# Finer start-up loading of the context and first weight unit, and a last output chunk shared between two engines

A Trainium2 kernel in raw Bass, reviewed for correctness before it was run.

## The reference

~~~python
import numpy as np
import jax
import jax.numpy as jnp
def _softmax(x, axis=-1):
    return jax.nn.softmax(x, axis=axis)
def _gelu(x):
    return jax.nn.gelu(x, approximate=True)
def _silu(x):
    return jax.nn.silu(x)
def _sigmoid(x):
    return jax.nn.sigmoid(x)
def _layernorm(x, axis=-1, eps=1e-05):
    m = jnp.mean(x, axis=axis, keepdims=True)
    v = jnp.var(x, axis=axis, keepdims=True)
    return (x - m) / jnp.sqrt(v + eps)
def _scatter_add(tgt, idx, src, axis=0):
    return tgt.at[idx].add(src)
def _segment_sum(src, seg, n):
    return jax.ops.segment_sum(src, seg, n)
kernel_name = 'mk_flamingo_gated_d1_seqx_r4_ab7b42'
def setup_inputs(seed: int=0):
    np.random.seed(seed)
    _w = jnp.asarray
    def _rec_inputs():
        import jax
        import jax.numpy as jnp
        _rk = jax.random.key(seed)
        x = -0.0003929 + 0.9999 * jax.random.normal(jax.random.fold_in(_rk, 1), (4, 512, 1024), jnp.float32)
        _lenS = 512 - jax.random.randint(jax.random.fold_in(_rk, 7), (4,), 0, max(1, 512 // 4) + 1, jnp.int32)
        _lenS2 = 64 - jax.random.randint(jax.random.fold_in(_rk, 8), (4,), 0, max(1, 64 // 4) + 1, jnp.int32)
        _ctx_4096P = jax.random.normal(jax.random.fold_in(_rk, 11), (4, 16, 1024), jnp.float32)
        _ctx_4096c = jax.random.dirichlet(jax.random.fold_in(_rk, 511), 0.3 * jnp.ones((16,), jnp.float32), (4, 64))
        _ctx_4096t = jnp.einsum('bsk,bkd->bsd', _ctx_4096c, _ctx_4096P)
        _ctx_4096t = _ctx_4096t * jax.lax.rsqrt(jnp.mean(jnp.square(_ctx_4096t)) + 1e-12) * 0.953939
        ctx_4096 = 2.81802e-05 + 1.00001 * (_ctx_4096t + 0.3 * jax.random.normal(jax.random.fold_in(_rk, 611), (4, 64, 1024), jnp.float32))
        _validS = jnp.arange(512)[None, :] < _lenS[:, None]
        _validS2 = jnp.arange(64)[None, :] < _lenS2[:, None]
        _causal = jnp.tril(jnp.ones((512, 512), dtype=bool))
        mask_BxSxS2_ff0 = jnp.where(jnp.ones((4, 512, 64), dtype=bool), 0.0, -1000000000.0).astype(jnp.float32)
        _g = jax.random.normal(jax.random.fold_in(_rk, 9001), (2, 1), jnp.float32)
        _g = jnp.sign(_g) * jnp.maximum(jnp.abs(_g), 1.0) + (_g == 0) * 1.0
        g_xattn = _g[0]
        g_ffn = _g[1]
        return (x, ctx_4096, mask_BxSxS2_ff0, g_xattn, g_ffn)
    x, ctx_4096, mask_BxSxS2_ff0, g_xattn, g_ffn = _rec_inputs()
    def _L0_xattn_setup():
        import jax, jax.numpy as jnp
        import numpy as np
        B, S, D = (4, 256, 1024)
        HQ, HKV, DK, DV = (32, 8, 128, 128)
        def apply_rope(x, positions):
            d = x.shape[-1]
            inv_freq = 1.0 / 10000.0 ** (jnp.arange(0, d, 2, dtype=jnp.float32) / d)
            ang = positions.astype(jnp.float32)[:, None] * inv_freq[None, :]
            cos = jnp.cos(ang)[None, None]
            sin = jnp.sin(ang)[None, None]
            x1, x2 = (x[..., :d // 2], x[..., d // 2:])
            return jnp.concatenate([x1 * cos - x2 * sin, x2 * cos + x1 * sin], axis=-1)
        key = jax.random.key(seed)
        ks = jax.random.split(key, 8)
        return {'query': jax.random.normal(ks[0], (B, S, D), jnp.float32), 'key': jax.random.normal(ks[1], (B, S, D), jnp.float32), 'value': jax.random.normal(ks[2], (B, S, D), jnp.float32), 'mask': jnp.zeros((B, S, S), jnp.float32), 'wq': jax.random.normal(ks[3], (D, HQ * DK), jnp.float32) * 0.02, 'wk': jax.random.normal(ks[4], (D, HKV * DK), jnp.float32) * 0.02, 'wv': jax.random.normal(ks[5], (D, HKV * DV), jnp.float32) * 0.02, 'wo': jax.random.normal(ks[6], (HQ * DV, D), jnp.float32) * 0.02, 'curr_seq_pos': 0}
    _L0_xattn_all = _L0_xattn_setup()
    _L0_xattn_in = {k: v for k, v in _L0_xattn_all.items() if k in ('wq', 'wk', 'wv', 'wo')}
    del _L0_xattn_all
    def _L0_ffn_setup():
        import jax, jax.numpy as jnp
        import numpy as np
        @jax.custom_vjp
        def ste_sign(w):
            return jnp.sign(w)
        def _ste_fwd(w):
            return (jnp.sign(w), w)
        def _ste_bwd(w, g):
            mask = ((w > -1) & (w < 1)).astype(g.dtype)
            return (g * mask,)
        ste_sign.defvjp(_ste_fwd, _ste_bwd)
        key = jax.random.key(seed)
        k = jax.random.split(key, 6)
        B, S, H, O, E = (4, 512, 1024, 1024, 8)
        return {'x': jax.random.normal(k[0], (B, S, H), dtype=jnp.float32), 'weight': jax.random.normal(k[1], (O, H), dtype=jnp.float32) * 0.02, 'bias': jax.random.normal(k[2], (O,), dtype=jnp.float32) * 0.02, 'gate_w': jax.random.normal(k[3], (E, H), dtype=jnp.float32) * 0.02, 'in_channel_scale': jax.random.normal(k[4], (E, H), dtype=jnp.float32), 'out_channel_scale': jax.random.normal(k[5], (E, O), dtype=jnp.float32)}
    _L0_ffn_all = _L0_ffn_setup()
    _L0_ffn_in = {k: v for k, v in _L0_ffn_all.items() if k in ('weight', 'bias', 'gate_w', 'in_channel_scale', 'out_channel_scale')}
    del _L0_ffn_all
    return {'x': x, 'ctx_4096': ctx_4096, 'mask_BxSxS2_ff0': mask_BxSxS2_ff0, 'g_xattn': g_xattn, 'g_ffn': g_ffn, 'L0_xattn_wq': _L0_xattn_in['wq'], 'L0_xattn_wk': _L0_xattn_in['wk'], 'L0_xattn_wv': _L0_xattn_in['wv'], 'L0_xattn_wo': _L0_xattn_in['wo'], 'L0_ffn_weight': _L0_ffn_in['weight'], 'L0_ffn_bias': _L0_ffn_in['bias'], 'L0_ffn_gate_w': _L0_ffn_in['gate_w'], 'L0_ffn_in_channel_scale': _L0_ffn_in['in_channel_scale'], 'L0_ffn_out_channel_scale': _L0_ffn_in['out_channel_scale']}
def reference(x, ctx_4096, mask_BxSxS2_ff0, g_xattn, g_ffn, L0_xattn_wq, L0_xattn_wk, L0_xattn_wv, L0_xattn_wo, L0_ffn_weight, L0_ffn_bias, L0_ffn_gate_w, L0_ffn_in_channel_scale, L0_ffn_out_channel_scale):
    import jax
    import jax.numpy as jnp
    def _L0_xattn_ref(query, key, value, mask, wq, wk, wv, wo, curr_seq_pos):
        import jax, jax.numpy as jnp
        import numpy as np
        B, S, D = (4, 256, 1024)
        HQ, HKV, DK, DV = (32, 8, 128, 128)
        def apply_rope(x, positions):
            d = x.shape[-1]
            inv_freq = 1.0 / 10000.0 ** (jnp.arange(0, d, 2, dtype=jnp.float32) / d)
            ang = positions.astype(jnp.float32)[:, None] * inv_freq[None, :]
            cos = jnp.cos(ang)[None, None]
            sin = jnp.sin(ang)[None, None]
            x1, x2 = (x[..., :d // 2], x[..., d // 2:])
            return jnp.concatenate([x1 * cos - x2 * sin, x2 * cos + x1 * sin], axis=-1)
        bs, sq, _ = query.shape
        sk = key.shape[1]
        n_groups = HQ // HKV
        q = (query @ wq).reshape(bs, sq, HQ, DK).transpose(0, 2, 1, 3)
        k = (key @ wk).reshape(bs, sk, HKV, DK)
        v = (value @ wv).reshape(bs, sk, HKV, DV)
        k = jnp.repeat(k, n_groups, axis=2).transpose(0, 2, 1, 3)
        v = jnp.repeat(v, n_groups, axis=2).transpose(0, 2, 1, 3)
        scale = jnp.sqrt(jnp.float32(DK))
        pos = curr_seq_pos + jnp.arange(sq)
        q = apply_rope(q, pos)
        k = apply_rope(k, curr_seq_pos + jnp.arange(sk))
        scores = jnp.einsum('bhqd,bhkd->bhqk', q, k) / scale
        m = jax.lax.dynamic_slice(mask, (0, curr_seq_pos, 0), (bs, sq, sk))
        attn = jax.nn.softmax(scores + m[:, None, :, :], axis=-1)
        out = jnp.einsum('bhqk,bhkd->bhqd', attn, v)
        out = out.transpose(0, 2, 1, 3).reshape(bs, sq, HQ * DV)
        return out @ wo
    def _L0_ffn_ref(x, weight, bias, gate_w, in_channel_scale, out_channel_scale):
        import jax, jax.numpy as jnp
        import numpy as np
        @jax.custom_vjp
        def ste_sign(w):
            return jnp.sign(w)
        def _ste_fwd(w):
            return (jnp.sign(w), w)
        def _ste_bwd(w, g):
            mask = ((w > -1) & (w < 1)).astype(g.dtype)
            return (g * mask,)
        ste_sign.defvjp(_ste_fwd, _ste_bwd)
        B, S, H = x.shape
        xf = x.reshape(-1, H)
        router_logits = xf @ gate_w.T
        routing = jax.nn.softmax(router_logits.astype(jnp.float32), axis=1).astype(x.dtype)
        in_scale = routing @ in_channel_scale
        out_scale = routing @ out_channel_scale
        wb = ste_sign(weight)
        out = xf * in_scale @ wb.T * out_scale + bias
        return out.reshape(B, S, -1)
    x = x + jnp.tanh(g_xattn[0]) * _L0_xattn_ref(_layernorm(x, axis=-1), ctx_4096, ctx_4096, mask_BxSxS2_ff0, L0_xattn_wq, L0_xattn_wk, L0_xattn_wv, L0_xattn_wo, 0)
    x = x + jnp.tanh(g_ffn[0]) * _L0_ffn_ref(_layernorm(x, axis=-1), L0_ffn_weight, L0_ffn_bias, L0_ffn_gate_w, L0_ffn_in_channel_scale, L0_ffn_out_channel_scale)
    return x
_drawn_inputs = setup_inputs
def setup_inputs(seed=0):
    import zlib
    import numpy as np
    out = dict(_drawn_inputs(seed))
    spreads = {}
    factors = {'L0_ffn_bias': 8.0}
    for name, (base, spread) in spreads.items():
        noise = np.random.default_rng([zlib.crc32(name.encode()), seed]).standard_normal(out[name].shape)
        drawn = base * np.exp(spread * noise) if base else spread * noise
        out[name] = jnp.asarray(drawn.astype(out[name].dtype))
    for name, factor in factors.items():
        out[name] = (out[name] * factor).astype(out[name].dtype)
    return out
~~~

## The kernel before

This version passed the check below.

Parts that the change does not touch are left out, as marked.

~~~python
from contextlib import ExitStack
from dataclasses import dataclass
import concourse.bass as bass
import numpy as np
from concourse import mybir
ALU = mybir.AluOpType
ACT = mybir.ActivationFunctionType
AX = mybir.AxisListType
F32 = mybir.dt.float32
F32R = mybir.dt.float32r
P = 128
B, S, D = 4, 512, 1024
SK = 64
HQ, HKV, DK = 32, 8, 128
E = 8
EPS = 1e-5
T = B * S
KT = D // P
HP = HQ // 2
HALF = DK // 2
TT = S // P
CTX = B * SK
GP = HKV // 2
NLN = T // P
PB = 2
NH = 2
CW = D // NH
BT = 256
NB = T // BT
WO_BUFS = 2
EARLY_P = 10
BLK = 32
NBLK = S // BLK
SOFTMAX_STEPS = 7
R = 4 * E
STRIP = 32
STRIPS = P // STRIP
# ... lines 38 to 56 left out
def prepare(nc, block, sems, a, scratch, x_hi, x_lo, w_raw, w_hi, w_lo, ident):
    NU = 2 * HKV
    UNITS = NU + 2
    KH = KT // 2
    XB = 3
    KEYS_AT, VALUES_AT = 6, HKV + 6
    with ExitStack() as ctx:
        def sb(name, shape, dt=F32):
            return ctx.enter_context(nc.sbuf_tensor(name, shape, dt))
        def sem(name):
            return sems.enter_context(nc.semaphore(name))
# ... lines 68 to 81 left out
        rstd = sb("rstd", [P, 2])
        mean_rstd = sb("mean_rstd", [P, 2])
        shift = sb("shift", [P, 2])
        minus_half = sb("minus_half", [P, 1])
        minus_one = sb("minus_one", [P, 1])
        kv_ps = [ctx.enter_context(nc.psum_tensor(f"kv_ps{i}", [P, 512], F32)) for i in range(4)]
        xt_ps = [ctx.enter_context(nc.psum_tensor(f"xt_ps{i}", [P, 4, P], F32)) for i in range(4)]
        ident_in = sem("ident_in")
        tables_in = sem("tables_in")
        ctx_in = [sem(f"ctx_in{h}") for h in range(2)]
        ctx_hi_ready = sem("ctx_hi_ready")
        ctx_lo_ready = sem("ctx_lo_ready")
        w_in = [sem(f"kw_in{i}") for i in range(4)]
        w_hi_ready = sem("kw_hi_ready")
        w_lo_ready = sem("kw_lo_ready")
        kv_done = sem("kv_done")
        k_read = sem("k_read")
        k_roped = sem("k_roped")
        k_stored = sem("k_stored")
# ... lines 101 to 110 left out
        shift_ready = sem("shift_ready")
        xn_ready = sem("xn_ready")
        xt_ready = sem("xt_ready")
        x_hi_ready = sem("x_hi_ready")
        x_lo_ready = sem("x_lo_ready")
        def raw(n):
            return w_raw[:, n % 2] if n % 4 < 2 else spare_raw[:, n % 2]
        def half(h):
            return slice(h * KH, (h + 1) * KH)
        def turn_tile(pe, i):
            if i == 0:
                pe.wait_ge(ident_in, 16)
            pe.wait_ge(xn_ready, i + 1)
            wait(pe, x_lo_ready, i - 1)
            for k in range(KT):
                last = pe.transpose(xt_ps[2 * (i % 2) + k // 4][:, k % 4, :],
                                    xn[:, i % 2, k * P:(k + 1) * P], ident[:])
            last.then_inc(xt_ready, 1)
        @block.sync
        def _(sp):
            def load_unit(n):
                if n >= 4:
                    sp.wait_ge(w_lo_ready, 2 * (n - 3))
                elif n >= 2:
                    sp.wait_ge(ctx_lo_ready, 2)
                sp.dma_start(raw(n), a["wkv"][n] if n < NU else a["wq"][0, n - NU]).then_inc(w_in[n % 4], 16)
            def store_keys(gp):
                sp.wait_ge(k_roped, gp + 1)
                for c in range(2):
                    sp.dma_start(scratch["keys"][c, gp * P:(gp + 1) * P, :], k_rot[:, 2 * c, :]).then_inc(k_stored, 16)
            def store_values(g):
                sp.wait_ge(v_lo_ready, g + 1)
                for c, part in enumerate((v_hi, v_lo)):
                    sp.dma_start(scratch["values"][c, g], part[:, g % 2].bitcast(F32)).then_inc(v_stored[g % 2], 16)
            for h in range(2):
                src = a["ctx_t"].rearrange("(k p) t -> p k t", p=P)[:, half(h)]
                sp.dma_start(ctx_raw[:, half(h)], src).then_inc(ctx_in[h], 16)
                load_unit(h)
            for i in range(XB):
                sp.dma_start(x_in[:, i], a["x"][i * P:(i + 1) * P, :]).then_inc(x_in_sem[i], 16)
            for n in range(2, UNITS):
                load_unit(n)
                if n >= KEYS_AT and n % 2 == 0 and (n - KEYS_AT) // 2 < GP:
                    store_keys((n - KEYS_AT) // 2)
                if n >= VALUES_AT:
                    store_values(n - VALUES_AT)
            for g in range(UNITS - VALUES_AT, HKV):
                store_values(g)
        @block.tensor
        def _(pe):
            for n in range(NU):
                if n < NU:
                    if n >= 4 + HKV:
                        pe.wait_ge(v_lo_ready, n - 4 - HKV + 1)
                    elif n >= 4:
                        pe.wait_ge(k_read, (n - 4) // 2 + 1)
                    for h in range(2):
                        if n == 0:
                            pe.wait_ge(ctx_hi_ready, h + 1)
                            pe.wait_ge(ctx_lo_ready, h + 1)
                        pe.wait_ge(w_hi_ready, 2 * n + h + 1)
                        pe.wait_ge(w_lo_ready, 2 * n + h + 1)
                        for k in range(h * KH, (h + 1) * KH):
                            last = three(pe, kv_ps[n % 4][:, 0:CTX], w_hi[:, n % 2, k, :], w_lo[:, n % 2, k, :],
                                         ctx_hi[:, k, :], ctx_lo[:, k, :], k == 0, k == KT - 1)
                        last.then_inc(kv_done, 1)
                if 1 <= n < NU:
                    turn_tile(pe, n - 1)
        @block.scalar
        def _(act):
            def split_unit(n):
                act.wait_ge(w_in[n % 4], 16 * (n // 4 + 1))
                for h in range(2):
                    wait(act, kv_done, 2 * (n - 2) + h + 1)
                    nc.scalar.copy(w_hi[:, n % 2, half(h)], raw(n)[:, half(h)]).then_inc(w_hi_ready, 1)
            def load_x(i):
                act.wait_ge(xn_ready, i - XB + 1)
                act.dma_start(x_in[:, i % XB], a["x"][i * P:(i + 1) * P, :]).then_inc(x_in_sem[i % XB], 16)
            def normalise(i):
                act.wait_ge(shift_ready, i + 1)
                wait(act, xt_ready, i - 1)
                nc.scalar.activation(xn[:, i % 2], x_in[:, i % XB], ACT.Identity, bias=shift[:, i % 2:i % 2 + 1],
                                     scale=rstd[:, i % 2:i % 2 + 1]).then_inc(xn_ready, 1)
            def value_high(g):
                act.wait_ge(kv_done, 2 * (g + HKV) + 2)
                wait(act, v_stored[g % 2], 32 * (g // 2))
                nc.scalar.copy(v_hi[:, g % 2], kv_ps[g % 4][:, 0:CTX]).then_inc(v_hi_ready, 1)
            def turned(i):
                act.wait_ge(xt_ready, i + 1)
                for j in range(2):
                    last = nc.scalar.copy(x_hi[:, 4 * j:4 * j + 4, i * P:(i + 1) * P], xt_ps[2 * (i % 2) + j][:])
                last.then_inc(x_hi_ready, 1)
            act.dma_start(ident[:], a["ident"]).then_inc(ident_in, 16)
            act.dma_start(cos_k[:], a["cos_k"]).then_inc(tables_in, 16)
            act.dma_start(sin_k[:], a["sin_k"]).then_inc(tables_in, 16)
            for h in range(2):
                act.wait_ge(ctx_in[h], 16)
                nc.scalar.copy(ctx_hi[:, half(h)], ctx_raw[:, half(h)]).then_inc(ctx_hi_ready, 1)
                if h == 0:
                    split_unit(0)
            for n in range(NU + 2):
                if n + 1 < UNITS:
                    split_unit(n + 1)
                if n < NLN:
                    normalise(n)
                if n + XB < NLN:
                    load_x(n + XB)
                if HKV <= n - 1 < NU:
                    value_high(n - 1 - HKV)
# ... lines 220 to 222 left out
        def _(pool):
            def reciprocal_deviation(i):
                at = (slice(None), slice(i % 2, i % 2 + 1))
                pool.wait_ge(var_ready, i + 1)
                wait(pool, xn_ready, i - 1)
                nc.gpsimd.tensor_tensor(rstd[at], var_eps[at], minus_half[:], ALU.pow).then_inc(rstd_ready, 1)
                pool.wait_ge(rstd_ready, i + 1)
                nc.gpsimd.tensor_tensor(mean_rstd[at], mean_var[:, i % 2, 0:1], rstd[at], ALU.mult).then_inc(mean_rstd_ready, 1)
                pool.wait_ge(mean_rstd_ready, i + 1)
                nc.gpsimd.tensor_tensor(shift[at], mean_rstd[at], minus_one[:], ALU.mult).then_inc(shift_ready, 1)
            nc.gpsimd.memset(minus_half[:], -0.5)
            nc.gpsimd.memset(minus_one[:], -1.0).then_inc(constants_ready, 1)
            pool.wait_ge(constants_ready, 1)
            for n in range(UNITS):
                for h in range(2):
                    pool.wait_ge(w_hi_ready, 2 * n + h + 1)
                    nc.gpsimd.tensor_tensor(w_lo[:, n % 2, half(h)], raw(n)[:, half(h)], w_hi[:, n % 2, half(h)].bitcast(F32),
                                            ALU.subtract).then_inc(w_lo_ready, 1)
# ... lines 241 to 245 left out
        def _(dve):
            def statistics(i):
# ... lines 248 to 255 left out
                nc.vector.tensor_scalar(var_eps[:, i % 2:i % 2 + 1], mean_var[:, i % 2, 1:2], EPS, None,
                                        ALU.add).then_inc(var_ready, 1)
            def rotate(gp):
                k1, k2 = kv_ps[(2 * gp) % 4][:, 0:CTX], kv_ps[(2 * gp + 1) % 4][:, 0:CTX]
                dve.wait_ge(kv_done, 2 * (2 * gp + 2))
                wait(dve, k_stored, 32 * gp)
                nc.vector.tensor_tensor(k_rot[:, 0], k1, cos_k[:], ALU.mult)
                nc.vector.tensor_tensor(k_rot[:, 1], k2, sin_k[:], ALU.mult)
                nc.vector.tensor_tensor(k_rot[:, 2], k2, cos_k[:], ALU.mult)
                nc.vector.tensor_tensor(k_rot[:, 3], k1, sin_k[:], ALU.mult).then_inc(k_read, 1)
                dve.wait_ge(k_read, gp + 1)
                nc.vector.tensor_tensor(k_rot[:, 0], k_rot[:, 0], k_rot[:, 1], ALU.subtract)
                nc.vector.tensor_tensor(k_rot[:, 2], k_rot[:, 2], k_rot[:, 3], ALU.add).then_inc(k_roped, 1)
            def value_low(g):
                dve.wait_ge(v_hi_ready, g + 1)
                wait(dve, v_stored[g % 2], 32 * (g // 2))
                nc.vector.tensor_tensor(v_lo[:, g % 2], kv_ps[g % 4][:, 0:CTX], v_hi[:, g % 2].bitcast(F32),
                                        ALU.subtract).then_inc(v_lo_ready, 1)
            def turned_low(i):
                dve.wait_ge(x_hi_ready, i + 1)
                for j in range(2):
                    at = (slice(None), slice(4 * j, 4 * j + 4), slice(i * P, (i + 1) * P))
                    last = nc.vector.tensor_tensor(x_lo[at], xt_ps[2 * (i % 2) + j][:], x_hi[at].bitcast(F32), ALU.subtract)
                last.then_inc(x_lo_ready, 1)
            for h in range(2):
                dve.wait_ge(ctx_hi_ready, h + 1)
                nc.vector.tensor_tensor(ctx_lo[:, half(h)], ctx_raw[:, half(h)], ctx_hi[:, half(h)].bitcast(F32),
                                        ALU.subtract).then_inc(ctx_lo_ready, 1)
            statistics(0)
            dve.wait_ge(tables_in, 32)
            for n in range(NU + 2):
                if n + 1 < NLN:
                    statistics(n + 1)
                if 0 <= n - 1 < HKV and (n - 1) % 2 == 1:
                    rotate((n - 1) // 2)
                if HKV <= n - 1 < NU:
# ... lines 292 to 298 left out
def attend_and_finish(nc, block, prepared, a, scratch, until_heads, x_hi, x_lo, w_raw, w_hi, w_lo, ident, out):
    VW_BUFS = 4
    NACC = TT
    PAIRS = B // PB
    ROUNDS = PAIRS * NH
    PHASES = ROUNDS * PB
    LAST = PHASES - 1
    SHORT_VW = {4: 0, 8: 1, 12: 2}
    FIRST_WO = {5: 11, 6: 12, 7: 13, 8: 14, 9: 15, 11: 16, 12: 17, 14: 18, 15: 19}
    LONG_WO = {0: 8, 1: 9, 2: 10, 3: 11, 4: 12, 5: 13, 6: 14, 7: 15, 8: 16, 9: 17, 11: 18, 13: 19}
    SHORT_WO = {4: 20, 8: 21, 12: 22, 14: 23}
    THREE_PLACES = 22
    P_LAG = 4
    NT = BT // P
    NC = NT * 2
    HW = D // 2
    NW = 4
    STEPS = NC * KT
    STEPS_G = 2 * B
    HEAD_STEPS = HKV * STEPS_G
    LAST_G = HKV - 1
    with ExitStack() as ctx:
        def sem(name):
            return ctx.enter_context(nc.semaphore(name))
        with ExitStack() as heads:
            def sb(name, shape, dt=F32):
                return heads.enter_context(nc.sbuf_tensor(name, shape, dt))
# ... lines 326 to 346 left out
        def sb(name, shape, dt=F32):
            return ctx.enter_context(nc.sbuf_tensor(name, shape, dt))
        banks = [ctx.enter_context(nc.psum_tensor(f"bank{i}", [P, 512], F32)) for i in range(8)]
# ... lines 350 to 363 left out
        def pieces(stack, name, plain=()):
            found = [{}, {}]
            for part in range(2):
                for at in reversed(range(2 * KT)):
                    dtype = F32 if (at, part) in plain else F32R
                    found[part][at] = stack.enter_context(nc.sbuf_tensor(f"{name}_{part}_{at}", [P, PB * S], dtype, side="right"))
# ... lines 370 to 374 left out
        with ExitStack() as project:
            in_project = pieces(project, "project")
        def half_piece(at, part, half):
            return in_project[part][at][:, half * S:(half + 1) * S]
        p_hi, p_lo = ([half_piece(early(3 + n // 2), part, n % 2) if n < EARLY_P else p_left[:, n - EARLY_P, part] for n in range(HP)]
# ... lines 380 to 407 left out
        in_feed = pieces(ctx, "feed", plain)
        def piece(at, part):
            return in_feed[part][at][:]
        def by_channel(at):
            return [piece(at, part).rearrange("p (k t) -> p k t", t=BT) for part in range(2)]
        x1n = [piece(early(0), t) for t in range(NT)]
# ... lines 414 to 561 left out
                slot(2 * g + 1, 1)
            for i in range(NB - 2, NB + 1):
                slot(i, i % 2)
        def vw_bank(k, h):
            return vw_ps[k % 2 if k >= HP else 0][h]
        def wk(i, m):
            return (wk_first if isinstance(i, int) and i == 0 else wk_later)[m]
        def of_m(pieces, m):
            return pieces[m // 2][:, 2 * (m % 2):2 * (m % 2) + 2, :]
        def x1_loads(i):
            return 16 * (i // 2 + 1)
        @block.sync
        def _(sp):
            def load_w(hp, c):
                if isinstance(hp, int) and hp == 1:
                    sp.wait_ge(prepared.w_lo_ready, 2 * (2 * HKV + 1 + c))
                wait(sp, w_lo_ready, 2 * (hp - 2) + c + 1)
                sp.dma_start(w_raw[:, c], a["wq"][bass.ds(hp, 1), c].rearrange("o p k n -> p (o k) n")).then_inc(w_in[c], 16)
            def load_keys(g):
                wait(sp, key_lo_ready, 2 * g)
                for c in range(2):
                    for h in range(2):
                        src = scratch["keys"][c].rearrange("(g f) t -> g f t", f=HALF)[bass.ds(g, 1)]
                        sp.dma_start(key_raw[h * HALF:(h + 1) * HALF, c],
                                     src.rearrange("o f (b s) -> (o f) b s", b=B)).then_inc(key_in, 16)
            def store_probs(g, j):
                u, i = STEPS_G * g + j, j % 2
# ... lines 589 to 594 left out
            def load_values(pair):
                for i in range(2):
                    sp.wait_ge(prepared.v_stored[i], 32 * HKV // 2)
                for n, part in enumerate((vt_hi, vt_lo)):
                    src = scratch["values"][n].rearrange("g p t -> p g t")[:, :, pair * P:(pair + 1) * P]
                    sp.dma_start(part[pair].bitcast(F32), src).then_inc(vt_in[pair], 16)
            def load_probs(phase, hp):
                batch, _ = batch_and_half(phase)
# ... lines 603 to 650 left out
            def first_block(hp):
# ... lines 652 to 660 left out
                load_signs(hp)
            sp.wait_ge(prepared.kv_done, 2 * 2 * HKV)
            sp.dma_start(cos_q[:], a["cos_q"]).then_inc(consts_in, 16)
            sp.dma_start(sin_q[:], a["sin_q"]).then_inc(consts_in, 16)
# ... lines 665 to 720 left out
            def load(i, j):
                sp.wait_ge(x1n_ready, i - 1)
                sp.wait_ge(x1b_ready, i - 1)
                sp.dma_start(x1[j], rows_block(scratch["x1"], i)).then_inc(x1_in[j], 16)
            def slot(i, j):
                if has(i, -2):
                    load(i + 2, j)
                if has(i, 1):
                    for c in range(NC):
                        sp.wait_ge(y_ready, NC * (i - 1) + c + 1)
                        dst = out.rearrange("(i n p) (h w) -> i n h p w", p=P, n=NT, h=2)[bass.ds(i - 1, 1), c // 2, c % 2]
                        sp.dma_start(dst.rearrange("o p w -> (o p) w"), y[:, c]).then_inc(y_stored[c], 16)
            load(2, 0)
            sp.wait_ge(x1_stored, 16 * PHASES)
            over_blocks(sp, slot)
            for c in range(NC):
                sp.wait_ge(y_stored[c], 16 * NB)
        @block.tensor
        def _(pe):
            def queries(g, j, c, ks):
# ... lines 741 to 743 left out
                if isinstance(g, int) and g == 0 and ks[0] == 0 and j < B:
                    if j == 0:
                        pe.wait_ge(prepared.w_hi_ready, 2 * (2 * HKV + 1 + c))
                        pe.wait_ge(prepared.w_lo_ready, 2 * (2 * HKV + 1 + c))
                    pe.wait_ge(prepared.v_lo_ready, min(HKV, HKV - 3 + 2 * j + c))
                    pe.wait_ge(prepared.x_lo_ready, max(TT * (j + 1), NLN - 1 if j == 1 else 0))
                if b == 0 and ks[0] == 0:
                    wait(pe, w_hi_ready, 2 * (hp - 1) + c + 1)
                    wait(pe, w_lo_ready, 2 * (hp - 1) + c + 1)
                if c == 0 and ks[0] == 0:
# ... lines 754 to 825 left out
            def products(i, j, steps):
                for step in steps:
                    c, k = step // KT, step % KT
                    t, h = c // 2, c % 2
                    if k == 0:
                        wait(pe, os_copied, NC * i + c)
                        pe.matmul(o_ps[:], r_stack_t[:, j, t * P:(t + 1) * P], scale_stack[1][:, h * HW:(h + 1) * HW],
                                  start=True, stop=True).then_inc(os_done, 1)
                        wait(pe, y_part_ready, NC * i + c - 1)
                    if c == 0 and k % 2 == 0:
                        pe.wait_ge(xs_lo_ready, NW * i + k // 2 + 1)
# ... lines 837 to 956 left out
        def _(act):
# ... lines 958 to 1005 left out
            def split_wo(k, h):
# ... lines 1007 to 1010 left out
                wait(act, vw_done, u - 2 * WO_BUFS + 1)
                nc.scalar.copy(wo_hi[:, k % WO_BUFS, h], wo_raw_half(k, h)).then_inc(wo_hi_ready, 1)
            def split_vw(k, h):
                rnd, hp = k // HP, k % HP
                rows_of = slice(h * SK, (h + 1) * SK)
                act.wait_ge(vw_done, 2 * k + h + 1)
                if k >= VW_BUFS:
                    act.wait_ge(av_done, place((k - VW_BUFS) // HP * PB, (k - VW_BUFS) % HP) + 1)
                nc.scalar.copy(vw_first_hi[k % VW_BUFS][rows_of], vw_bank(k, h)[0:SK, :]).then_inc(vw_hi_ready, 1)
                if rnd >= 1:
                    act.wait_ge(av_done, place((rnd - 1) * PB + 1, hp) + 1)
                nc.scalar.copy(vw_kept_hi[hp][rows_of], vw_bank(k, h)[SK:P, :]).then_inc(vw_hi_ready, 1)
            def sign(k):
                act.wait_ge(sign_raw_in[k % 2], 16 * (k // 2 + 1))
# ... lines 1025 to 1028 left out
            def store_sign(k):
                act.wait_ge(sign_ready, k + 1)
                act.dma_start(scratch["signs"][k], rows[:, k % 2]).then_inc(sign_stored[k % 2], 16)
            def signs(at):
                if at == 0:
                    all_stored(act)
# ... lines 1035 to 1042 left out
            def copy_out_scales(i, c):
                act.wait_ge(os_done, NC * i + c + 1)
                wait(act, y_part_ready, NC * i + c - 1)
                nc.scalar.copy(out_scale[:, c % 2], o_ps[:]).then_inc(os_copied, 1)
            def normalise(i, j, t):
                if t == 0:
# ... lines 1049 to 1053 left out
            def turned(i, m):
                act.wait_ge(tb_done, NW * i + m + 1)
                nc.scalar.copy(of_m(x1n_t, m), wk(i, m)[:].rearrange("p (k t) -> p k t", k=2)).then_inc(x1n_t_ready, 1)
            def copy_logits(i):
                act.wait_ge(logits_done, i + 1)
                wait(act, lt_done, i)
                if isinstance(i, int) and i == 0:
                    act.wait_ge(wo_lo_ready, 2 * ROUNDS * HP)
                nc.scalar.copy(logits_t, r_ps[:, 0:BT]).then_inc(logits_copied, 1)
            def routing_exp(i):
                act.wait_ge(r_shift_ready, i + 1)
                nc.scalar.activation(r_exp, routing[:], ACT.Exp).then_inc(r_exp_ready, 1)
            def copy_routing(i, j):
                act.wait_ge(rt_done, i + 1)
                wait(act, os_done, NC * (i - 1))
                nc.scalar.copy(r_stack_t[:, j, :], r_ps[:, 0:BT]).then_inc(r_stack_t_ready, 1)
            def high(i, j, m):
                act.wait_ge(xs_ready, NW * i + m + 1)
                nc.scalar.copy(of_m(xs_hi[j], m), of_m(xs, m)).then_inc(xs_hi_ready, 1)
            def first_block(hp):
                if hp == 0:
# ... lines 1075 to 1137 left out
            def slot(i, j):
# ... lines 1139 to 1154 left out
                if has(i, 0):
                    wait(act, f_done, NC * (i - 1))
                    high(i, j, 0)
                    high(i, j, 1)
# ... lines 1159 to 1165 left out
        def _(pool):
            def split_w(hp, c):
                pool.wait_ge(w_hi_ready, 2 * (hp - 1) + c + 1)
                nc.gpsimd.tensor_tensor(w_lo[:, c], w_raw[:, c], w_hi[:, c].bitcast(F32), ALU.subtract).then_inc(w_lo_ready, 1)
            def query_low(g, j):
                u = STEPS_G * g + j
# ... lines 1172 to 1175 left out
            def turned_low(g, j):
                u, i = STEPS_G * g + j, j % 2
                pool.wait_ge(pt_hi_ready, u + 1)
                wait(pool, pt_stored[i], 32 * (4 * g + j // 2))
                nc.gpsimd.tensor_tensor(pt_lo[:, i], pt[:], pt_hi[:, i].bitcast(F32), ALU.subtract).then_inc(pt_lo_ready, 1)
            def over_sums(g, j):
                u = STEPS_G * g + j
                pool.wait_ge(inv_ready, u + 1)
                wait(pool, pt_ready, u)
                nc.gpsimd.tensor_tensor(probs[:], shifted[:], row_inv[:].unsqueeze(2).to_broadcast([P, NBLK, BLK]),
                                        ALU.mult).then_inc(probs_ready, 1)
            def step(g, j):
                hp = 2 * g + j // B
# ... lines 1189 to 1208 left out
            def deviation(i):
                pool.wait_ge(var_ready, i + 1)
                wait(pool, x1n_ready, i)
                nc.gpsimd.tensor_tensor(rstd[:], var_eps[:], minus_half[:], ALU.pow).then_inc(rstd_ready, 1)
                pool.wait_ge(rstd_ready, i + 1)
                nc.gpsimd.tensor_tensor(shift[:], mean_var[:, :, 0], rstd[:], ALU.mult).then_inc(mean_scaled, 1)
                pool.wait_ge(mean_scaled, i + 1)
                nc.gpsimd.tensor_tensor(shift[:], shift[:], minus_one[:], ALU.mult).then_inc(shift_ready, 1)
            def with_bias(i, j):
                wait(pool, y_ready, NC * (i - 1))
                pool.wait_ge(x1_in[j], x1_loads(i))
                for t in range(NT):
                    done = nc.gpsimd.tensor_tensor(x1b[j][t], x1[j][:, t], bias, ALU.add)
                done.then_inc(x1b_ready, 1)
            def add(i, j, c):
                t, h = c // 2, c % 2
                pool.wait_ge(y_part_ready, NC * i + c + 1)
                pool.wait_ge(x1b_ready, i + 1)
                wait(pool, y_stored[c], 16 * i)
                nc.gpsimd.tensor_tensor(y[:, c], y_part[:, c % 2], x1b[j][t][:, h * HW:(h + 1) * HW], ALU.add).then_inc(y_ready, 1)
            def split_low(k, h):
                i = k % WO_BUFS
                pool.wait_ge(wo_hi_ready, 2 * k + h + 1)
                nc.gpsimd.tensor_tensor(wo_lo[:, i, h], wo_raw_half(k, h), wo_hi[:, i, h].bitcast(F32), ALU.subtract).then_inc(wo_lo_ready, 1)
            over_key_heads(pool, step)
            split_low(1, 0)
            split_low(1, 1)
            query_low(LAST_G, STEPS_G - 1)
            for k in range(2, ROUNDS * HP):
# ... lines 1238 to 1247 left out
                elif k == 2 * HP:
                    all_stored(pool)
                    nc.gpsimd.memset(minus_one[:], -1.0)
                    nc.gpsimd.memset(minus_half[:], -0.5).then_inc(half_ready, 1)
            pool.wait_ge(half_ready, 1)
            deviation(0)
# ... lines 1254 to 1271 left out
        def _(dve):
# ... lines 1273 to 1277 left out
            def rotate(g, j):
# ... lines 1279 to 1281 left out
                nc.vector.tensor_tensor(rope_ps[:], q1, cos_q[:], ALU.mult)
                nc.vector.tensor_tensor(prod[:], q2, sin_q[:], ALU.mult).then_inc(prod_ready, 1)
                dve.wait_ge(prod_ready, 2 * u + 1)
                wait(dve, q_lo_ready, 2 * u - 1)
                nc.vector.tensor_tensor(rot[:, 0], rope_ps[:], prod[:], ALU.subtract).then_inc(rot_ready, 1)
                dve.wait_ge(rot_ready, 2 * u + 1)
                nc.vector.tensor_tensor(prod[:], q1, sin_q[:], ALU.mult)
                nc.vector.tensor_tensor(rope_ps[:], q2, cos_q[:], ALU.mult).then_inc(prod_ready, 1)
                dve.wait_ge(prod_ready, 2 * u + 2)
                wait(dve, q_lo_ready, 2 * u)
                nc.vector.tensor_tensor(rot[:, 1], rope_ps[:], prod[:], ALU.add).then_inc(rot_ready, 1)
            def add_mask(g, j):
                if isinstance(g, int) and g == 0 and j == 0:
                    dve.wait_ge(mask_in, 16)
                dve.wait_ge(st_done, STEPS_G * g + j + 1)
                nc.vector.tensor_tensor(masked[:, j % 2], st_ps[:], mask[:, j % B], ALU.add).then_inc(masked_ready, 1)
            def turn_scores(g, j):
                u = STEPS_G * g + j
# ... lines 1300 to 1321 left out
            def sums(g, j):
                u = STEPS_G * g + j
                part = part_ps_late if after_heads(g, j, 5) else part_ps
                dve.wait_ge(exps_ready, u + 1)
                nc.vector.tensor_reduce(part_sum[:], shifted[:], AX.X, ALU.add).then_inc(softmax_step, 1)
                dve.wait_ge(softmax_step, SOFTMAX_STEPS * u + 5)
                nc.vector.tensor_copy(part[:, 1], part_sum[:]).then_inc(softmax_step, 1)
                dve.wait_ge(softmax_step, SOFTMAX_STEPS * u + 6)
                both_halves(row_sum, part_sum, part[:, 1], ALU.add).then_inc(softmax_step, 1)
                dve.wait_ge(softmax_step, SOFTMAX_STEPS * u + 7)
                wait(dve, probs_ready, u)
# ... lines 1333 to 1358 left out
            def rows_done(phase, t):
# ... lines 1360 to 1363 left out
                nc.vector.scalar_tensor_tensor(out=x_q[:, t], in0=acc_ps[t][:], scalar=tanh_x[:, 0:1], in1=x_q[:, t],
                                               op0=ALU.mult, op1=ALU.add).then_inc(x1_ready, 1)
            def statistics(i, j):
                dve.wait_ge(x1_in[j], x1_loads(i))
# ... lines 1368 to 1375 left out
            def mean_variance(i):
# ... lines 1377 to 1379 left out
                dve.wait_ge(mean_ready, i + 1)
                nc.vector.tensor_scalar(var_eps[:], mean_var[:, :, 1], EPS, None, ALU.add).then_inc(var_ready, 1)
            def shifted_logits(i):
                dve.wait_ge(lt_done, i + 1)
# ... lines 1384 to 1387 left out
            def stacked_routing(i):
                dve.wait_ge(r_exp_ready, i + 1)
                nc.vector.tensor_reduce(r_sum[:], r_exp, AX.X, ALU.add).then_inc(r_sum_ready, 1)
                dve.wait_ge(r_sum_ready, i + 1)
                nc.vector.reciprocal(r_inv[:], r_sum[:]).then_inc(r_inv_ready, 1)
                dve.wait_ge(r_inv_ready, i + 1)
                nc.vector.tensor_tensor(r_probs, r_exp, r_inv[:].unsqueeze(2).to_broadcast([P, NT, E]),
                                        ALU.mult).then_inc(routing_ready, 1)
                dve.wait_ge(routing_ready, i + 1)
                wait(dve, rt_done, i)
# ... lines 1398 to 1407 left out
            def scaled_input(i, m):
                dve.wait_ge(is_done, NW * i + m + 1)
                wait(dve, xs_lo_ready, NW * (i - 1) + m + 1)
                nc.vector.tensor_tensor(of_m(xs, m), wk(i, m)[:].rearrange("p (k t) -> p k t", k=2), of_m(x1n_t, m), ALU.mult).then_inc(xs_ready, 1)
            def low(i, j, m):
                dve.wait_ge(xs_hi_ready, NW * i + m + 1)
                nc.vector.tensor_tensor(of_m(xs_lo[j], m), of_m(xs, m), of_m(xs_hi[j], m).bitcast(F32), ALU.subtract).then_inc(xs_lo_ready, 1)
            def scaled(i, c):
                dve.wait_ge(f_done, NC * i + c + 1)
                dve.wait_ge(os_copied, NC * i + c + 1)
                wait(dve, y_ready, NC * i + c - 1)
                nc.vector.tensor_tensor(y_part[:, c % 2], f_ps[c % 2][:], out_scale[:, c % 2], ALU.mult).then_inc(y_part_ready, 1)
            def first_block(hp):
                if hp == 0:
                    slot_free(dve, -1)
                    for n in range(2):
                        done = nc.vector.memset(scale_stack[n].bitcast(F32), 0.0)
                    done.then_inc(zeroed, 1)
                elif hp == 2:
                    slot_free(dve, 1)
                    nc.vector.memset(r_stack_t.bitcast(F32), 0.0).then_inc(zeroed, 1)
                elif hp == 3:
                    dve.wait_ge(scales_in, 16 * (STRIPS + 1))
                    dve.wait_ge(small_in, 48)
                    nc.vector.tensor_scalar(scale_raw[1][0:R], scale_raw[1][0:R], tanh_f[0:R, 0:1], None, ALU.mult).then_inc(scales_step, 1)
                    dve.wait_ge(scales_step, 1)
                    dve.wait_ge(zeroed, 1)
# ... lines 1435 to 1448 left out
                elif hp == 7:
                    dve.wait_ge(bias_in, 16)
                    nc.vector.tensor_scalar(bias, bias, tanh_f[:, 0:1], None, ALU.mult).then_inc(bias_ready, 1)
                    statistics(1, 1)
                elif hp == 8:
# ... lines 1454 to 1467 left out
            def rows_of_phase(phase):
# ... lines 1469 to 1471 left out
                for t in range(NACC):
                    rows_done(phase, t)
            dve.wait_ge(prepared.kv_done, 2 * 2 * HKV)
            for part in (key_hi, key_lo):
                done = nc.vector.memset(part[:].bitcast(F32), 0.0)
# ... lines 1477 to 1539 left out
                        if m >= 1:
                            low(i, j, m - 1)
                if has(i, 1):
                    scaled(i - 1, 2)
                if has(i, 0):
                    low(i, j, NW - 1)
                if has(i, 1):
                    scaled(i - 1, 3)
            over_blocks(dve, slot)
_OUT = ((B, S, D), "float32")
def build(nc, a, out):
    scratch = {
        "keys": nc.dram_tensor("keys_scratch", (2, HKV * HALF, CTX), F32, kind="Internal").ap(),
        "values": nc.dram_tensor("values_scratch", (2, HKV, P, CTX), F32, kind="Internal").ap(),
        "probs": nc.dram_tensor("probs_scratch", (2, HP, P, T), F32, kind="Internal").ap(),
        "signs": nc.dram_tensor("signs_scratch", (KT, P, D), F32, kind="Internal").ap(),
        "x1": nc.dram_tensor("x1_scratch", (T, D), F32, kind="Internal").ap(),
    }
    with ExitStack() as kept:
        ident = kept.enter_context(nc.sbuf_tensor("ident", [P, P], F32))
        w_raw = kept.enter_context(nc.sbuf_tensor("w_raw", [P, 2, KT, P], F32))
        kept.enter_context(nc.sbuf_tensor("edge", [P, 24], F32, side="right"))
        w_hi, w_lo = (kept.enter_context(nc.sbuf_tensor(name, [P, 2, KT, P], F32R, side="right")) for name in ("w_hi", "w_lo"))
        with ExitStack() as until_heads:
            x_hi, x_lo = (until_heads.enter_context(nc.sbuf_tensor(name, [P, KT, T], F32R, side="right")) for name in ("x_hi", "x_lo"))
# ... lines 1565 to 1567 left out
def constants():
# ... lines 1569 to 1574 left out
    return {
        "minus_if_lo": np.tile(-(row // E % 2 == 1).astype(np.float32)[:, None], (STRIPS, 1)), "strip_sum": np.tile(np.eye(STRIP, E, dtype=np.float32), (STRIPS, 1)),
        "ident": np.eye(P, dtype=np.float32), "cos_q": cos, "sin_q": sin,
        "cos_k": np.tile(cos[:, :SK] * scale, (1, B)), "sin_k": np.tile(sin[:, :SK] * scale, (1, B)),
    }
def laid_out(x, ctx_4096, mask_BxSxS2_ff0, g_xattn, g_ffn, L0_xattn_wq, L0_xattn_wk, L0_xattn_wv, L0_xattn_wo,
# ... lines 1581 to 1584 left out
    return {
        "x": n(x).reshape(T, D),
        "ctx_t": n(ctx_4096).reshape(CTX, D).T,
        "mask": np.tile(n(mask_BxSxS2_ff0).transpose(2, 0, 1), (2, 1, 1)),
# ... lines 1589 to 1595 left out
        "scales": np.stack([np.tile(n(s), (4, 1)) for s in (L0_ffn_in_channel_scale, L0_ffn_out_channel_scale)], 1),
    }
def kernel(**inputs):
# ... lines 1599 to 1602 left out
    for name, value in (laid_out(**inputs) | constants()).items():
        value = np.ascontiguousarray(value)
        arrays[f"in_{name}"] = value
        aps[name] = nc.dram_tensor(f"in_{name}", value.shape, mybir.dt.from_np(value.dtype), kind="ExternalInput").ap()
    out = nc.dram_tensor("out_y", (T, D), F32, kind="ExternalOutput").ap()
# ... lines 1608 to 1611 left out
~~~

## The change

The start of the kernel loads the context in three pieces and the first weight unit in two, interleaved on the sync queue, so that splitting and the first matmuls begin sooner. The idle first rounds of `w_in[2]` and `w_in[3]` carry the extra arrivals, and `arrivals(n)` accounts for them. At the end, the last chunk of the last block is halved: GpSimd adds the bias-plus-residual for the first 256 columns while VectorE scales and adds the other 256. This shortens the tail before the final store.

~~~diff
--- before.py
+++ after.py
@@ -87,9 +87,9 @@
         kv_ps = [ctx.enter_context(nc.psum_tensor(f"kv_ps{i}", [P, 512], F32)) for i in range(4)]
         xt_ps = [ctx.enter_context(nc.psum_tensor(f"xt_ps{i}", [P, 4, P], F32)) for i in range(4)]
         ident_in = sem("ident_in")
         tables_in = sem("tables_in")
-        ctx_in = [sem(f"ctx_in{h}") for h in range(2)]
+        ctx_in = [sem(f"ctx_in{q}") for q in range(2)]
         ctx_hi_ready = sem("ctx_hi_ready")
         ctx_lo_ready = sem("ctx_lo_ready")
         w_in = [sem(f"kw_in{i}") for i in range(4)]
         w_hi_ready = sem("kw_hi_ready")
@@ -116,8 +116,12 @@
         def raw(n):
             return w_raw[:, n % 2] if n % 4 < 2 else spare_raw[:, n % 2]
         def half(h):
             return slice(h * KH, (h + 1) * KH)
+        def third(q):
+            return slice(2 * q, 2 * q + 2) if q < 2 else half(1)
+        def arrivals(n):
+            return 16 * (n // 4 + 1 + (n % 4 >= 2))
         def turn_tile(pe, i):
             if i == 0:
                 pe.wait_ge(ident_in, 16)
             pe.wait_ge(xn_ready, i + 1)
@@ -131,9 +135,9 @@
             def load_unit(n):
                 if n >= 4:
                     sp.wait_ge(w_lo_ready, 2 * (n - 3))
                 elif n >= 2:
-                    sp.wait_ge(ctx_lo_ready, 2)
+                    sp.wait_ge(ctx_lo_ready, 3)
                 sp.dma_start(raw(n), a["wkv"][n] if n < NU else a["wq"][0, n - NU]).then_inc(w_in[n % 4], 16)
             def store_keys(gp):
                 sp.wait_ge(k_roped, gp + 1)
                 for c in range(2):
@@ -141,12 +145,15 @@
             def store_values(g):
                 sp.wait_ge(v_lo_ready, g + 1)
                 for c, part in enumerate((v_hi, v_lo)):
                     sp.dma_start(scratch["values"][c, g], part[:, g % 2].bitcast(F32)).then_inc(v_stored[g % 2], 16)
-            for h in range(2):
-                src = a["ctx_t"].rearrange("(k p) t -> p k t", p=P)[:, half(h)]
-                sp.dma_start(ctx_raw[:, half(h)], src).then_inc(ctx_in[h], 16)
-                load_unit(h)
+            ctx_src = a["ctx_t"].rearrange("(k p) t -> p k t", p=P)
+            sp.dma_start(ctx_raw[:, third(0)], ctx_src[:, third(0)]).then_inc(ctx_in[0], 16)
+            sp.dma_start(raw(0)[:, half(0)], a["wkv"][0][:, half(0)]).then_inc(w_in[2], 16)
+            sp.dma_start(ctx_raw[:, third(1)], ctx_src[:, third(1)]).then_inc(ctx_in[1], 16)
+            sp.dma_start(raw(0)[:, half(1)], a["wkv"][0][:, half(1)]).then_inc(w_in[0], 16)
+            sp.dma_start(ctx_raw[:, third(2)], ctx_src[:, third(2)]).then_inc(w_in[3], 16)
+            load_unit(1)
             for i in range(XB):
                 sp.dma_start(x_in[:, i], a["x"][i * P:(i + 1) * P, :]).then_inc(x_in_sem[i], 16)
             for n in range(2, UNITS):
                 load_unit(n)
@@ -164,26 +171,30 @@
                         pe.wait_ge(v_lo_ready, n - 4 - HKV + 1)
                     elif n >= 4:
                         pe.wait_ge(k_read, (n - 4) // 2 + 1)
                     for h in range(2):
-                        if n == 0:
-                            pe.wait_ge(ctx_hi_ready, h + 1)
-                            pe.wait_ge(ctx_lo_ready, h + 1)
                         pe.wait_ge(w_hi_ready, 2 * n + h + 1)
                         pe.wait_ge(w_lo_ready, 2 * n + h + 1)
                         for k in range(h * KH, (h + 1) * KH):
+                            if n == 0 and k in (0, 2, 4):
+                                pe.wait_ge(ctx_hi_ready, k // 2 + 1)
+                                pe.wait_ge(ctx_lo_ready, k // 2 + 1)
                             last = three(pe, kv_ps[n % 4][:, 0:CTX], w_hi[:, n % 2, k, :], w_lo[:, n % 2, k, :],
                                          ctx_hi[:, k, :], ctx_lo[:, k, :], k == 0, k == KT - 1)
                         last.then_inc(kv_done, 1)
                 if 1 <= n < NU:
                     turn_tile(pe, n - 1)
         @block.scalar
         def _(act):
             def split_unit(n):
-                act.wait_ge(w_in[n % 4], 16 * (n // 4 + 1))
+                act.wait_ge(w_in[n % 4], arrivals(n))
                 for h in range(2):
-                    wait(act, kv_done, 2 * (n - 2) + h + 1)
-                    nc.scalar.copy(w_hi[:, n % 2, half(h)], raw(n)[:, half(h)]).then_inc(w_hi_ready, 1)
+                    split_half(n, h)
+            def split_half(n, h):
+                wait(act, kv_done, 2 * (n - 2) + h + 1)
+                nc.scalar.copy(w_hi[:, n % 2, half(h)], raw(n)[:, half(h)]).then_inc(w_hi_ready, 1)
+            def context_high(q):
+                nc.scalar.copy(ctx_hi[:, third(q)], ctx_raw[:, third(q)]).then_inc(ctx_hi_ready, 1)
             def load_x(i):
                 act.wait_ge(xn_ready, i - XB + 1)
                 act.dma_start(x_in[:, i % XB], a["x"][i * P:(i + 1) * P, :]).then_inc(x_in_sem[i % XB], 16)
             def normalise(i):
@@ -202,13 +213,18 @@
                 last.then_inc(x_hi_ready, 1)
             act.dma_start(ident[:], a["ident"]).then_inc(ident_in, 16)
             act.dma_start(cos_k[:], a["cos_k"]).then_inc(tables_in, 16)
             act.dma_start(sin_k[:], a["sin_k"]).then_inc(tables_in, 16)
-            for h in range(2):
-                act.wait_ge(ctx_in[h], 16)
-                nc.scalar.copy(ctx_hi[:, half(h)], ctx_raw[:, half(h)]).then_inc(ctx_hi_ready, 1)
-                if h == 0:
-                    split_unit(0)
+            act.wait_ge(ctx_in[0], 16)
+            context_high(0)
+            act.wait_ge(w_in[2], 16)
+            split_half(0, 0)
+            act.wait_ge(ctx_in[1], 16)
+            context_high(1)
+            act.wait_ge(w_in[0], 16)
+            split_half(0, 1)
+            act.wait_ge(w_in[3], 16)
+            context_high(2)
             for n in range(NU + 2):
                 if n + 1 < UNITS:
                     split_unit(n + 1)
                 if n < NLN:
@@ -276,11 +292,11 @@
                 for j in range(2):
                     at = (slice(None), slice(4 * j, 4 * j + 4), slice(i * P, (i + 1) * P))
                     last = nc.vector.tensor_tensor(x_lo[at], xt_ps[2 * (i % 2) + j][:], x_hi[at].bitcast(F32), ALU.subtract)
                 last.then_inc(x_lo_ready, 1)
-            for h in range(2):
-                dve.wait_ge(ctx_hi_ready, h + 1)
-                nc.vector.tensor_tensor(ctx_lo[:, half(h)], ctx_raw[:, half(h)], ctx_hi[:, half(h)].bitcast(F32),
+            for q in range(3):
+                dve.wait_ge(ctx_hi_ready, q + 1)
+                nc.vector.tensor_tensor(ctx_lo[:, third(q)], ctx_raw[:, third(q)], ctx_hi[:, third(q)].bitcast(F32),
                                         ALU.subtract).then_inc(ctx_lo_ready, 1)
             statistics(0)
             dve.wait_ge(tables_in, 32)
             for n in range(NU + 2):
@@ -567,8 +583,10 @@
         def wk(i, m):
             return (wk_first if isinstance(i, int) and i == 0 else wk_later)[m]
         def of_m(pieces, m):
             return pieces[m // 2][:, 2 * (m % 2):2 * (m % 2) + 2, :]
+        def ended(i, c):
+            return isinstance(i, int) and i == NB - 1 and c == NC - 1
         def x1_loads(i):
             return 16 * (i // 2 + 1)
         @block.sync
         def _(sp):
@@ -726,9 +744,9 @@
                 if has(i, -2):
                     load(i + 2, j)
                 if has(i, 1):
                     for c in range(NC):
-                        sp.wait_ge(y_ready, NC * (i - 1) + c + 1)
+                        sp.wait_ge(y_ready, NC * (i - 1) + c + 1 + ended(i - 1, c))
                         dst = out.rearrange("(i n p) (h w) -> i n h p w", p=P, n=NT, h=2)[bass.ds(i - 1, 1), c // 2, c % 2]
                         sp.dma_start(dst.rearrange("o p w -> (o p) w"), y[:, c]).then_inc(y_stored[c], 16)
             load(2, 0)
             sp.wait_ge(x1_stored, 16 * PHASES)
@@ -1224,9 +1242,10 @@
                 t, h = c // 2, c % 2
                 pool.wait_ge(y_part_ready, NC * i + c + 1)
                 pool.wait_ge(x1b_ready, i + 1)
                 wait(pool, y_stored[c], 16 * i)
-                nc.gpsimd.tensor_tensor(y[:, c], y_part[:, c % 2], x1b[j][t][:, h * HW:(h + 1) * HW], ALU.add).then_inc(y_ready, 1)
+                w = HW // 2 if ended(i, c) else HW
+                nc.gpsimd.tensor_tensor(y[:, c, 0:w], y_part[:, c % 2, 0:w], x1b[j][t][:, h * HW:h * HW + w], ALU.add).then_inc(y_ready, 1)
             def split_low(k, h):
                 i = k % WO_BUFS
                 pool.wait_ge(wo_hi_ready, 2 * k + h + 1)
                 nc.gpsimd.tensor_tensor(wo_lo[:, i, h], wo_raw_half(k, h), wo_hi[:, i, h].bitcast(F32), ALU.subtract).then_inc(wo_lo_ready, 1)
@@ -1415,9 +1434,17 @@
             def scaled(i, c):
                 dve.wait_ge(f_done, NC * i + c + 1)
                 dve.wait_ge(os_copied, NC * i + c + 1)
                 wait(dve, y_ready, NC * i + c - 1)
-                nc.vector.tensor_tensor(y_part[:, c % 2], f_ps[c % 2][:], out_scale[:, c % 2], ALU.mult).then_inc(y_part_ready, 1)
+                w = HW // 2 if ended(i, c) else HW
+                nc.vector.tensor_tensor(y_part[:, c % 2, 0:w], f_ps[c % 2][:, 0:w], out_scale[:, c % 2, 0:w], ALU.mult).then_inc(y_part_ready, 1)
+            def last_half(j):
+                i, c, at = NB - 1, NC - 1, slice(HW // 2, HW)
+                nc.vector.tensor_tensor(y_part[:, c % 2, at], f_ps[c % 2][:, at], out_scale[:, c % 2, at], ALU.mult).then_inc(y_part_ready, 1)
+                dve.wait_ge(y_part_ready, NC * NB + 1)
+                dve.wait_ge(x1b_ready, NB)
+                dve.wait_ge(y_stored[c], 16 * i)
+                nc.vector.tensor_tensor(y[:, c, at], y_part[:, c % 2, at], x1b[j][NT - 1][:, HW + HW // 2:], ALU.add).then_inc(y_ready, 1)
             def first_block(hp):
                 if hp == 0:
                     slot_free(dve, -1)
                     for n in range(2):
@@ -1545,8 +1572,9 @@
                     low(i, j, NW - 1)
                 if has(i, 1):
                     scaled(i - 1, 3)
             over_blocks(dve, slot)
+            last_half((NB - 1) % 2)
 _OUT = ((B, S, D), "float32")
 def build(nc, a, out):
     scratch = {
         "keys": nc.dram_tensor("keys_scratch", (2, HKV * HALF, CTX), F32, kind="Internal").ap(),
~~~

## The check

The check is the build for the chip, then a run in the instruction-level simulator with its race detector on. The run must end, and the outputs must be finite and agree with the reference within bounds. The ways it can end:

A. it passes
B. a data race: two accesses to the same memory (SBUF, PSUM or DRAM) that nothing orders, a PSUM bank conflict among them
C. a semaphore race: a wait that different increments can meet, or an increment or clear that is not ordered with a wait and can change what the wait sees
D. deadlock or hang: instructions wait on each other for ever, whether the build finds the cycle, the simulator stops, or the run times out
E. NaN or inf turns up in an output or on the way
F. wrong values: finite, but they differ from the reference by more than the check allows
G. a read of memory that was never written or still holds another tile's data, or an access out of bounds
H. the build refuses the kernel: no space, an operand or instruction that the hardware rules do not allow, or a check of the builder such as low-precision accumulation
I. the chip stops the program with an error

## The review, before the run

**Start-up counts.** `w_in[0]` receives unit 0's second half, then units 4, 8, 12 and 16. `arrivals(16)` is 80, which is five arrivals. `w_in[2]` receives unit 0's first half, then units 2, 6, 10 and 14, and `arrivals(2)` = 32 and `arrivals(14)` = 80 both match. `w_in[3]` receives context piece 2, then unit 3, and `arrivals(3)` = 32. `w_in[1]` is unchanged.

**Start-up semaphore reuse.** Unit 2 and unit 3 are issued only after `sp.wait_ge(ctx_lo_ready, 3)`. That implies `ctx_hi_ready` of 3, so ScalarE has already passed its waits for 16 on `w_in[2]` and `w_in[3]`. Unit 4 follows `w_lo_ready` of 2, hence the wait on `w_in[0]`. No early wait can be met by a later load.

**Start-up data.** `third` covers 0:2, 2:4 and 4:8. PE waits for 1, 2 and 3 on both context semaphores at k = 0, 2 and 4. GpSimd reads `raw(0)` after `w_hi_ready`, which `split_half` raises after each arrival. If `spare_raw` reuses the context staging, the wait for 3 covers every read of it. SP issues all the opening DMAs without waiting, so there is no cycle here.

**Tail shapes.** NB = 8, NC = 4, HW = 512. GpSimd covers `x1b` columns 512:768 and VectorE covers 768:1024, in `x1b[1][1]`, the right parity for block 7. The two engines write disjoint halves of `y[:, 3]`. Adding a bool to the wait value is harmless. No value changes, because the same multiply and add are done per element.

**Tail data ordering.** `y_part[:, 1]` is free after `wait(dve, y_ready, NC * i + c - 1)`, which is 30 and means `add(7, 1)` is done. The second half of `y[:, 3]` is protected by `dve.wait_ge(y_stored[c], 16 * i)` = 112. `x1b_ready` of 8 covers block 7. The same-engine read of `y_part` waits for `y_part_ready` of 33, and only VectorE raises that semaphore. `f_ps[1]` and `out_scale[:, 1]` have no later writer.

**Least trusted place: `y_ready` now has two incrementing engines.** Before the change only GpSimd raised it, in order, so each value named one chunk. For block 7, `add(7, 1)` makes 30, `add(7, 2)` makes 31 and `add(7, 3)` makes 32, with `last_half` supplying one more. SP waits for 29, 30, 31 and then 33.

The 33 is the full total and is safe in any order. The wait for 30 is safe because `scaled(7, 3)` itself saw 30 before `last_half` runs. The wait for 31 is not.

After observing 30, VectorE runs `scaled(7, 3)` and `last_half`. The remaining waits there are `f_done`, `os_copied`, `y_part_ready` of 33, `x1b_ready` of 8 and `y_stored[3]` of 112. Apart from `os_done` and `os_copied` themselves, the visible code feeding `f_done` and `os_copied` for this chunk waits only on `y_part_ready` of 30. `y_stored[3]` of 112 is block 6's store. None of these requires `add(7, 2)` to have finished.

So the VectorE increment can be the one that takes `y_ready` from 30 to 31. SP would then store `y[:, 2]` while GpSimd is still writing it.

The usual timing hides this. `add(7, 2)` starts after `scaled(7, 2)`, and a group of matmuls separates that from `scaled(7, 3)`. The values would therefore probably come out right. A detector that works from ordering rather than from times should still object: two unordered increments can each meet the wait for 31. A VectorE wait for `y_ready` ≥ 31 before the increment, or a separate semaphore for the second half, would have closed it.

**Others.** Every awaited total is reached, so a hang is unlikely. All slices are in bounds and written before they are read. Operands start at partition 0 and no GpSimd operand is in PSUM.

Chances: A 24%, B 6%, C 64%, D 2%, E 0.5%, F 1%, G 1%, H 1%, I 0.5%.

Forecast: C

## The result

The version failed with a semaphore race.

~~~text
SemaphoreRace: DVE (I-12640) increments semaphore 251:y_ready from 32 to 33 and is not ordered after SP (I-2539)'s wait for it >= 31, which can be met by Pool (I-10292) (incremented it to 31) and also by this update: on hardware the wait may pass after either.
~~~

## The repair

A later version passed the same check. Against the failing version:

~~~diff
--- before.py
+++ after.py
@@ -739,19 +739,21 @@
             def load(i, j):
                 sp.wait_ge(x1n_ready, i - 1)
                 sp.wait_ge(x1b_ready, i - 1)
                 sp.dma_start(x1[j], rows_block(scratch["x1"], i)).then_inc(x1_in[j], 16)
             def slot(i, j):
                 if has(i, -2):
                     load(i + 2, j)
                 if has(i, 1):
                     for c in range(NC):
-                        sp.wait_ge(y_ready, NC * (i - 1) + c + 1 + ended(i - 1, c))
+                        sp.wait_ge(y_ready, NC * (i - 1) + c + 1)
+                        if ended(i - 1, c):
+                            sp.wait_ge(y_part_ready, NC * NB + 2)
                         dst = out.rearrange("(i n p) (h w) -> i n h p w", p=P, n=NT, h=2)[bass.ds(i - 1, 1), c // 2, c % 2]
                         sp.dma_start(dst.rearrange("o p w -> (o p) w"), y[:, c]).then_inc(y_stored[c], 16)
             load(2, 0)
             sp.wait_ge(x1_stored, 16 * PHASES)
             over_blocks(sp, slot)
             for c in range(NC):
                 sp.wait_ge(y_stored[c], 16 * NB)
         @block.tensor
         def _(pe):
@@ -1437,19 +1439,19 @@
                 wait(dve, y_ready, NC * i + c - 1)
                 w = HW // 2 if ended(i, c) else HW
                 nc.vector.tensor_tensor(y_part[:, c % 2, 0:w], f_ps[c % 2][:, 0:w], out_scale[:, c % 2, 0:w], ALU.mult).then_inc(y_part_ready, 1)
             def last_half(j):
                 i, c, at = NB - 1, NC - 1, slice(HW // 2, HW)
                 nc.vector.tensor_tensor(y_part[:, c % 2, at], f_ps[c % 2][:, at], out_scale[:, c % 2, at], ALU.mult).then_inc(y_part_ready, 1)
                 dve.wait_ge(y_part_ready, NC * NB + 1)
                 dve.wait_ge(x1b_ready, NB)
                 dve.wait_ge(y_stored[c], 16 * i)
-                nc.vector.tensor_tensor(y[:, c, at], y_part[:, c % 2, at], x1b[j][NT - 1][:, HW + HW // 2:], ALU.add).then_inc(y_ready, 1)
+                nc.vector.tensor_tensor(y[:, c, at], y_part[:, c % 2, at], x1b[j][NT - 1][:, HW + HW // 2:], ALU.add).then_inc(y_part_ready, 1)
             def first_block(hp):
                 if hp == 0:
                     slot_free(dve, -1)
                     for n in range(2):
                         done = nc.vector.memset(scale_stack[n].bitcast(F32), 0.0)
                     done.then_inc(zeroed, 1)
                 elif hp == 2:
                     slot_free(dve, 1)
                     nc.vector.memset(r_stack_t.bitcast(F32), 0.0).then_inc(zeroed, 1)
~~~

## Which parts matter

Each of these was run through the same check:

- only the part of the repair at lines 748 to 748 (from `sp.wait_ge(y_ready, NC * (i - 1) + c + 1 + ended(i - 1, c))`) of the failing version: failed with a semaphore race, as before
- only the part of the repair at lines 1446 to 1446 (from `nc.vector.tensor_tensor(y[:, c, at], y_part[:, c % 2, at], x1b[j][NT -`) of the failing version: deadlocked ("DeadlockException: Deadlock detected! / simulate(): machine quiescent with 5 timeline(s) still parked — deadlock: /   core 0 I-12647: parked on SemWait { wait: SyncWait { sync_type: semaphore, id: 97, ant_name: Some("barrier_Pool_Activation_PE_DVE_SP_release"), wait_mode: sem_ge_imm, wait_value: Some(1), wait_reg: None }, receive_overhead_ns: 4 }")

## Why

**The fault.** Before the change only GpSimd raised `y_ready`, in `add`, so each value stood for one finished chunk of `y`. The change gave the semaphore a second incrementing engine. `last_half` on VectorE ends with `nc.vector.tensor_tensor(y[:, c, at], ...).then_inc(y_ready, 1)`, while `add` goes on raising it from GpSimd.

With NB = 8 and NC = 4, block 7's adds bring `y_ready` to 29, 30, 31 and 32, and VectorE adds one more, 33 in all. SP's waits for that block come from `sp.wait_ge(y_ready, NC * (i - 1) + c + 1 + ended(i - 1, c))` with i = 8. They are 29, 30, 31 and, for c = 3, 28 + 3 + 1 + 1 = 33.

The wait for 31 guards the store of `y[:, 2]`. VectorE has seen only 30, through `wait(dve, y_ready, NC * i + c - 1)` in `scaled(7, 3)`. The later waits in `last_half` are `y_part_ready` at 33, `x1b_ready` at 8 and `y_stored[3]` at 112. The first is raised by VectorE itself, and the last is block 6's store. None of them needs `add(7, 2)` to be finished. VectorE's increment may therefore be the one that takes 30 to 31, and SP may store chunk 2 while GpSimd is still adding it.

In the simulated run GpSimd was ahead. It brought the semaphore to 31 and then 32, and VectorE took it from 32 to 33. The detector still objected, because nothing orders VectorE's update after SP's wait for 31, and either update can meet that wait.

**The repair.** It moves the VectorE increment to `y_part_ready`, which in the lines shown only VectorE raises. The counts there are 32 from `scaled`, 33 from the multiply in `last_half` and 34 from its add. `y_ready` is GpSimd's alone again and ends at 32. SP waits for `y_ready` of 32 for the first half of `y[:, 3]` and for `sp.wait_ge(y_part_ready, NC * NB + 2)`, which is 34, for the second. This cures the fault, because each value again names one engine's finished work.

**The parts.** Both are needed.

- With only the SP lines changed, VectorE still raises `y_ready`, and the semaphore race came back. In that version `y_part_ready` would stop at 33 and the wait for 34 could never be met. That is arithmetic; the run ended on the race first.
- With only the VectorE line changed, `y_ready` stops at 32. SP's wait for 33 stands in its program before the store of `y[:, 3]` and before the closing `y_stored` waits. In that version `add(7, 3)` makes the last increment of `y_ready` in the lines shown, so no engine is left to supply the 33rd. The run deadlocked with five timelines parked, one of them at the `barrier_Pool_Activation_PE_DVE_SP_release` wait.

The start-up loading, `third`, `arrivals` and the half widths in `add` and `scaled` have nothing to do with the failure. The repair leaves them alone and passes.

**Not settled.** In the lines shown, VectorE's update is also not ordered after SP's waits for 29 and 30, yet the message names only 31. That fits a rule that spares waits already met by an increment VectorE has observed, but one message does not prove it. So it is open whether a VectorE wait for `y_ready` of 31 before its increment would satisfy the detector (not run).

## On a chip

It can do harm on a chip: if VectorE's increment lands before `add(7, 2)` completes, SP can send `y[:, 2]` to the output while GpSimd is still writing it, and the stored values can then be wrong. This rests on the code, on the tool's words "on hardware the wait may pass after either", and on the Trainium skill's "Trainium Architecture — The Big Picture", by which engines run in parallel and only semaphores order them. In the simulated timing GpSimd came first, so the harm was not seen.

## The review in hindsight

The review was right, and the deciding step was to list who raises `y_ready` after the change and test each SP wait against both engines. It found that VectorE had observed only 30 and named the wait for 31, the one in the tool's message. It also judged correctly that usual timing would hide the fault: the run shows 32 before VectorE's increment.

One remark goes further than the evidence: "A VectorE wait for `y_ready` ≥ 31 before the increment, or a separate semaphore for the second half, would have closed it." The first option would order VectorE after GpSimd's increment, which protects the data of chunk 2. The message, however, complains that the update "is not ordered after" SP's wait, and such a wait would not give that order. Whether the detector would accept it was not run. The second option is close to the repair, which puts VectorE's increment on a semaphore that GpSimd does not raise.

## What to carry to other kernels

When work is split so that a second engine signals on an existing counting semaphore, list every wait on that semaphore, not only the one whose value was raised. For each, ask whether the new increment could stand in for the one the wait means. A wait for the full total needs every increment, whichever lands last; an intermediate wait can be met early by a new increment that is not ordered behind the one it means. Giving each engine's completion its own semaphore, and moving the increment and the waiter together, passed here; moving either alone raced or deadlocked.
